# A change to a kernel

A Trainium2 kernel in Tile. Each change is traced through the code before it is run; then its result is given, and at the end why.

## The inputs

From the reference program:

~~~python
kernel_name = 'mk_macaron_d1_jaxref_r4_6a38c8'
~~~

The reference program's inputs, by name, type and shape:

~~~text
L0_attn_resid: float32 [2, 1024, 1024]
L0_attn_Wq: float32 [1024, 1024]
L0_attn_Wk: float32 [1024, 256]
L0_attn_Wv: float32 [1024, 256]
L0_attn_Wo: float32 [1024, 1024]
L0_ffn_gate_w: float32 [8, 1024]
L0_ffn_base_w: float32 [1024, 1024]
L0_ffn_base_b: float32 [1024]
L0_ffn_lora_A: float32 [8, 16, 1024]
L0_ffn_lora_B: float32 [8, 1024, 16]
~~~

## The kernel

This version passes the check below.

~~~python
from collections import deque
from contextlib import ExitStack
import concourse.bass as bass
import concourse.tile as tile
from concourse import bass_isa, mybir
from concourse.masks import make_identity
from concourse._compat import with_exitstack
FP = mybir.dt.float32
FPR = mybir.dt.float32r
HP = mybir.dt.float16
I32 = mybir.dt.int32
AF = mybir.ActivationFunctionType
ALU = mybir.AluOpType
AX = mybir.AxisListType
B, T, D = 2, 1024, 1024
NH, NKV, DH, GRP = 32, 8, 32, 4
E, R = 8, 16
P = 128
KB = D // P
NT = B * T // P
TPB = T // P
EPS = 1e-5
XS = 1024.0
MROW = 32768.0
NEG = 57344.0
LN_PSHIFT = 9.704060527839234
LOOK = 3
SKEW = 3
AHEAD = 5
SB, LB = 3, 2
PATTERNS = [
    ("aaapaaaapa", "pdpdpdpdpd"),
    ("aapaaaapaa", "pdppdpdpdp"),
    ("dadapdadad", "pdpdpdpdpd"),
]
@with_exitstack
def kernel_body(
    ctx: ExitStack,
    tc: tile.TileContext,
    x_in: bass.AP,
    wb_in: bass.AP,
    a_in: bass.AP,
    g_in: bass.AP,
    lb_in: bass.AP,
    bias_in: bass.AP,
    wq_in: bass.AP,
    wk_in: bass.AP,
    wv_in: bass.AP,
    wo_in: bass.AP,
    cos_in: bass.AP,
    sin_in: bass.AP,
    out: bass.AP,
):
    nc = tc.nc
    xf = x_in.rearrange("b t d -> (b t) d")
    of = out.rearrange("b t d -> (b t) d")
    const = ctx.enter_context(tc.tile_pool(name="const", bufs=1))
    wres = ctx.enter_context(tc.tile_pool(name="wres", bufs=1))
    small = ctx.enter_context(tc.tile_pool(name="small", bufs=SB))
    xp = ctx.enter_context(tc.tile_pool(name="xp", bufs=5))
    fpool = ctx.enter_context(tc.tile_pool(name="f32", bufs=2))
    hlp = ctx.enter_context(tc.tile_pool(name="hl", bufs=2))
    tp = ctx.enter_context(tc.tile_pool(name="tp", bufs=4))
    dram = ctx.enter_context(tc.tile_pool(name="dram", bufs=1, space=bass.MemoryType.DRAM))
    p_dense = ctx.enter_context(tc.tile_pool(name="p_dense", bufs=2, space=bass.MemoryType.PSUM))
    p_misc = ctx.enter_context(tc.tile_pool(name="p_misc", bufs=1, space=bass.MemoryType.PSUM))
    wsp = ctx.enter_context(tc.tile_pool(name="ws", bufs=3))
    rp = ctx.enter_context(tc.tile_pool(name="rp", bufs=1))
    stat = ctx.enter_context(tc.tile_pool(name="stat", bufs=1))
    p_s1 = ctx.enter_context(tc.tile_pool(name="p_s1", bufs=2, space=bass.MemoryType.PSUM))
    p_s2 = ctx.enter_context(tc.tile_pool(name="p_s2", bufs=2, space=bass.MemoryType.PSUM))
    p_av = ctx.enter_context(tc.tile_pool(name="p_av", bufs=1, space=bass.MemoryType.PSUM))
    ktp = ctx.enter_context(tc.tile_pool(name="kt", bufs=TPB + 1))
    vp = ctx.enter_context(tc.tile_pool(name="va", bufs=TPB + 1))
    ident = const.tile([P, P], FP)
    make_identity(nc, ident)
    negid = const.tile([P, P], HP)
    nc.gpsimd.tensor_scalar(negid, ident, NEG, 0.0, ALU.mult, ALU.add)
    cmask = const.tile([P, P], HP)
    nc.gpsimd.memset(cmask, 0.0)
    nc.gpsimd.affine_select(
        out=cmask, in_=cmask, compare_op=ALU.is_ge, fill=-NEG, base=0,
        pattern=[[-1, P]], channel_multiplier=1,
    )
    tri = const.tile([P, E, E], FP)
    nc.gpsimd.memset(tri, 1.0)
    nc.gpsimd.affine_select(
        out=tri, in_=tri, compare_op=ALU.is_gt, fill=0.0, base=0,
        pattern=[[1, E], [-1, E]], channel_multiplier=0,
    )
    mhalf = const.tile([P, 1], FP)
    nc.gpsimd.memset(mhalf, -0.5)
    half = const.tile([P, 1], FP)
    nc.gpsimd.memset(half, 0.5)
    pshift = const.tile([P, 1], FP)
    nc.gpsimd.memset(pshift, LN_PSHIFT)
    cosT = const.tile([P, TPB, DH // 2], FP)
    sinT = const.tile([P, TPB, DH], FP)
    bb = const.tile([P, D], FP)
    qst = [stat.tile([P, NH, P], HP, name=f"qst{j}") for j in range(2)]
    kst = stat.tile([P, NKV, P], HP)
    nc.gpsimd.memset(kst[:, :, 3 * DH : 3 * DH + 2], -MROW)
    nc.gpsimd.memset(kst[:, :, 3 * DH + 2 :], 0.0)
    xts, Ts = {}, {}
    pinned = [True]
    def pin(ins):
        if pinned[0]:
            tc.keep_in_program_order(ins)
    def load_x(t):
        xt = xp.tile([P, D], FP, name="xt")
        pin(nc.sync.dma_start(out=xt, in_=xf[bass.ts(t, P), :]))
        xts[t] = xt
    load_x(0)
    wb = wres.tile([P, 2, 2, KB, 512], HP)
    ag = wres.tile([P, 2, KB, P + E], HP)
    lbh = wres.tile([P, D], FPR)
    lbl = wres.tile([P, D], FPR)
    wstr = dram.tile([5, 2, P, 2, KB // 2, 512], HP)
    HK = KB // 2
    S, INV = {}, {}
    stream = deque()
    stage_ctx = ExitStack()
    stg = stage_ctx.enter_context(tc.tile_pool(name="stg", bufs=1))
    def piece(slot, srcs, h, eng):
        if slot is None:
            st = wsp.tile([P, HK, 512], FP, name="ws")
        elif slot >= 3:
            st = qst[slot - 3].rearrange("p h c -> p (h c)").bitcast(FP)
            st = st.rearrange("p (k n) -> p k n", n=512)
        else:
            st = stg.tile([P, HK, 512], FP, name=f"st{slot}")
        c = 0
        for src in srcs:
            n = src.shape[1]
            ins = eng.dma_start(
                out=st[:, :, c : c + n],
                in_=src[h * (D // 2) : (h + 1) * (D // 2), :].rearrange("(k p) n -> p k n", p=P),
            )
            pin(ins)
            c += n
        return st
    def pow2(aps, junk, name):
        am = small.tile([P, 2], FP, name="am")
        for j, (ap, jk) in enumerate(zip(aps, junk)):
            nc.scalar.activation(jk, ap, AF.Square, accum_out=am[:, j : j + 1])
        sq = small.tile([P, 1], FP, name="sq")
        nc.gpsimd.tensor_tensor(sq, am[:, 0:1], am[:, 1:2], ALU.add)
        ar = small.tile([P, 1], FP, name="ar")
        nc.gpsimd.partition_all_reduce(ar, sq, P, bass_isa.ReduceOp.max)
        nc.gpsimd.tensor_scalar(ar, ar, 2.0**-120, 2.0**120, ALU.max, ALU.min)
        nc.gpsimd.tensor_tensor(ar, ar, half, ALU.pow)
        e = small.tile([P, 1], FP, name="e")
        nc.vector.tensor_scalar(e.bitcast(I32), ar.bitcast(I32), 0x7F800000, None, ALU.bitwise_and)
        tag = "_".join(map(str, name))
        s = const.tile([P, 1], FP, name="s_" + tag)
        nc.vector.reciprocal(s, e)
        nc.vector.tensor_scalar(s, s, 16384.0, None, ALU.mult)
        inv = const.tile([P, 1], FP, name="i_" + tag)
        nc.gpsimd.tensor_scalar(inv, e, 1.0 / 16384.0, 0.0, ALU.mult, ALU.add)
        S[name], INV[name] = s, inv
    def split(hi, lo, src, s, k):
        if k % 4 == 3:
            nc.gpsimd.tensor_scalar(hi, src, s, 0.0, ALU.mult, ALU.add)
        else:
            nc.scalar.activation(hi, src, AF.Copy, scale=s)
        nc.vector.scalar_tensor_tensor(lo, src, s, hi, ALU.mult, ALU.subtract)
    def prep_base(n, sts):
        pow2(sts, [wb[:, n, 0, h * HK : (h + 1) * HK, :] for h in range(2)], ("b", n))
        for k in range(KB):
            split(wb[:, n, 0, k, :], wb[:, n, 1, k, :], sts[k // HK][:, k % HK, :], S["b", n], k)
        u = const.tile([P, 1], FP, name=f"uf{n}")
        nc.gpsimd.tensor_scalar(u, INV["b", n], 0.5 / XS, 0.0, ALU.mult, ALU.add)
        S["uf", n] = u
    def prep_gate(sts):
        pow2(sts, [ag[:, 0, h * HK : (h + 1) * HK, :] for h in range(2)], ("a",))
        for h in range(2):
            k = slice(h * HK, (h + 1) * HK)
            split(ag[:, 0, k], ag[:, 1, k], sts[h], S["a",], 0)
        cg = const.tile([P, 1], FP)
        nc.gpsimd.tensor_scalar(cg, INV["a",], 1.0 / XS, 0.0, ALU.mult, ALU.add)
        inva2 = const.tile([P, 1], FP)
        nc.gpsimd.tensor_scalar(inva2, INV["a",], 2.0, 0.0, ALU.mult, ALU.add)
        S["cg"], S["inva2"] = cg, inva2
    def prep_lora(st):
        for n in range(2):
            c = bass.ts(n, 512)
            nc.scalar.activation(lbh[:, c], st[:, c], AF.Copy, scale=S["b", n])
            nc.vector.scalar_tensor_tensor(
                lbl[:, c], st[:, c], S["b", n], lbh[:, c].bitcast(FP), ALU.mult, ALU.subtract
            )
        nc.scalar.mul(bb, bb, 0.5)
    KV = [wk_in, wv_in]
    CHUNKS = {
        2: (KV, [(("k",), 0, 256), (("v",), 256, 512)]),
        0: ([wq_in[:, 0:512]], [(("q", 0), 0, 512)]),
        1: ([wq_in[:, 512:1024]], [(("q", 1), 0, 512)]),
        3: ([wo_in[:, 0:512]], [(("o", 0), 0, 512)]),
        4: ([wo_in[:, 512:1024]], [(("o", 1), 0, 512)]),
    }
    staged, written = {}, set()
    def stage(ci, h, slot, eng):
        staged[ci, h] = piece(slot, CHUNKS[ci][0], h, eng)
    def prep_stream(ci, after, keep):
        parts = CHUNKS[ci][1]
        sts = [staged.pop((ci, h)) for h in range(2)]
        sps = []
        for h in range(2):
            sps.append(wsp.tile([P, 2, HK, 512], HP, name="ws"))
            if h == 0:
                for name, c0, c1 in parts:
                    pow2([st[:, :, c0:c1] for st in sts], [sps[0][:, j, :, c0:c1] for j in range(2)], name)
                    yield
            sp = sps[h]
            for k in range(HK):
                for name, c0, c1 in parts:
                    split(sp[:, 0, k, c0:c1], sp[:, 1, k, c0:c1], sts[h][:, k, c0:c1], S[name], k)
                yield
            nc.scalar.dma_start(out=wstr[ci, h], in_=sp)
            if keep:
                stream.append((ci, sp))
            if after[h]:
                stage(*after[h], nc.sync)
            yield True
    def prep_rest():
        yield from prep_stream(3, [(2, 1, 0), (0, 0, 1)], False)
        yield from prep_stream(4, [(0, 1, 2), None], False)
        yield from prep_stream(2, [None, (1, 0, 0)], True)
        for j in range(2):
            nc.gpsimd.memset(qst[j][:, :, 3 * DH :], 0.0)
        yield from prep_stream(0, [(1, 1, 1), None], True)
        yield from prep_stream(1, [None, None], True)
    def scales():
        for n in range(2):
            c = const.tile([P, 1], FP, name=f"cs{n}")
            nc.vector.scalar_tensor_tensor(
                c, INV["q", n], 2.0**26 / (DH**0.5), INV["k",], ALU.mult, ALU.mult
            )
            S["cs", n] = c
            u = const.tile([P, 1], FP, name=f"uo{n}")
            nc.vector.scalar_tensor_tensor(
                u, INV["v",], 1024.0, INV["o", n], ALU.mult, ALU.mult
            )
            S["uo", n] = u
    class Split:
        def __init__(self, n):
            self.hl = hlp.tile([P, 2 * D], HP, name="hl")
            self.tt = tp.tile([P, 2 * KB, P], HP, name="tt")
            self.n, self.done = n, 0
        def add(self, src, act=False):
            w, i = D // self.n, self.done
            src = src[:, i * w : (i + 1) * w]
            hi = self.hl[:, 2 * i * w : (2 * i + 1) * w]
            if act:
                nc.scalar.copy(hi, src)
            else:
                nc.gpsimd.tensor_scalar(hi, src, 1.0, 0.0, ALU.mult, ALU.add)
            nc.vector.tensor_tensor(self.hl[:, (2 * i + 1) * w : (2 * i + 2) * w], src, hi, ALU.subtract)
            m = 2 * KB // self.n
            pin(
                nc.sync.dma_start_transpose(
                    out=self.tt[:, i * m : (i + 1) * m, :], in_=self.hl[:, 2 * i * w : (2 * i + 2) * w]
                )
            )
            self.done += 1
        def high(self, k):
            m = KB // self.n
            return self.tt[:, k // m * 2 * m + k % m, :]
        def low(self, k):
            m = KB // self.n
            return self.tt[:, k // m * 2 * m + m + k % m, :]
    def layernorm(xt, act=False, n=1):
        st = small.tile([P, 2, 6], FP, name="bst")
        for c in range(2):
            nc.vector.bn_stats(st[:, c, :], xt[:, bass.ts(c, 512)])
        mv = small.tile([P, 2], FP, name="mv")
        nc.vector.bn_aggr(mv, st.rearrange("p a b -> p (a b)"))
        ve = small.tile([P, 1], FP, name="ve")
        nc.gpsimd.tensor_scalar(ve, mv[:, 1:2], EPS, None, ALU.add)
        r = small.tile([P, 1], FP, name="r")
        nc.gpsimd.tensor_tensor(r, ve, mhalf, ALU.pow)
        n1 = small.tile([P, 1], FP, name="n1")
        nc.vector.scalar_tensor_tensor(n1, ve, r, r, ALU.mult, ALU.mult)
        nc.vector.tensor_scalar(n1, n1, -0.5 * XS, 1.5 * XS, ALU.mult, ALU.add)
        rs = small.tile([P, 1], FP, name="rs")
        nc.vector.tensor_tensor(rs, n1, r, ALU.mult)
        nb = small.tile([P, 1], FP, name="nb")
        nc.vector.scalar_tensor_tensor(nb, mv[:, 0:1], -1.0, rs, ALU.mult, ALU.mult)
        xn = fpool.tile([P, D], FP, name="xn")
        sp = Split(n)
        for i in range(n):
            c = bass.ts(i, D // n)
            nc.scalar.activation(xn[:, c], xt[:, c], AF.Identity, bias=nb, scale=rs)
            sp.add(xn, act)
        return sp
    def dense(ps, tt, wsel, n=512, last=True):
        for k in range(KB):
            wh, wl = wsel(k)
            th, tl = tt.high(k), tt.low(k)
            nc.tensor.matmul(ps, lhsT=th, rhs=wh, start=(k == 0), stop=False)
            nc.tensor.matmul(ps, lhsT=th, rhs=wl, start=False, stop=False)
            nc.tensor.matmul(ps, lhsT=tl, rhs=wh, start=False, stop=(last and k == KB - 1))
            if k % 2 == 1:
                yield
    def prefetch(ci):
        halves = ((ci, 0), (ci, 1)) if ci is not None else ((3, 0), (4, 0), (3, 1))
        for ci, h in halves:
            w = wsp.tile([P, 2, HK, 512], HP, name="ws")
            nc.sync.dma_start(out=w, in_=wstr[ci, h])
            stream.append((ci, w))
    order = deque()
    def dense_streamed(ps, tt, ci):
        halves = []
        for h in range(2):
            c, w = stream.popleft()
            assert c == ci
            halves.append(w)
        def wsel(k):
            w = halves[k // (KB // 2)]
            return w[:, 0, k % (KB // 2), :], w[:, 1, k % (KB // 2), :]
        yield from dense(ps, tt, wsel)
        if order:
            prefetch(order.popleft())
    def ffn(xt, tt, done):
        psa = p_misc.tile([P, 512], FP, name="misc")
        yield from dense(psa[:, 0 : P + E], tt, lambda k: (ag[:, 0, k, :], ag[:, 1, k, :]))
        nc.gpsimd.tensor_tensor(xt, xt, bb, ALU.add)
        lg = small.tile([P, E], FP, name="lg")
        nc.scalar.activation(lg, psa[:, P : P + E], AF.Copy, scale=S["cg"])
        nv = small.tile([P, 1], FP, name="nv")
        nc.vector.tensor_reduce(nv, lg, AX.X, ALU.max, negate=True)
        ex = small.tile([P, E], FP, name="ex")
        nc.scalar.activation(ex, lg, AF.Exp, bias=nv)
        fe = lg.unsqueeze(1).to_broadcast([P, E, E])
        ee = lg.unsqueeze(2).to_broadcast([P, E, E])
        lw = small.tile([P, E, R], FP, name="lw", bufs=1)
        gt, eq = lw[:, :, 0:E], lw[:, :, E : 2 * E]
        nc.vector.tensor_tensor(gt, fe, ee, ALU.is_gt)
        nc.vector.tensor_tensor(eq, fe, ee, ALU.is_equal)
        nc.vector.tensor_tensor(eq, eq, tri, ALU.mult)
        nc.vector.tensor_tensor(gt, gt, eq, ALU.add)
        rk = small.tile([P, E], FP, name="rk")
        nc.vector.tensor_reduce(rk, gt, AX.X, ALU.add)
        nc.vector.scalar_tensor_tensor(ex, rk, 1.5, ex, ALU.is_lt, ALU.mult)
        sm = small.tile([P, 1], FP, name="sm")
        nc.vector.tensor_reduce(sm, ex, AX.X, ALU.add)
        nc.vector.reciprocal(sm, sm)
        nc.vector.tensor_scalar(ex, ex, sm, S["inva2"], ALU.mult, ALU.mult)
        nc.vector.tensor_tensor(
            lw, psa[:, 0:P].rearrange("p (e r) -> p e r", r=R),
            ex.unsqueeze(2).to_broadcast([P, E, R]), ALU.mult,
        )
        yield True
        psb = [None, None]
        lh = ll = None
        for n in range(2):
            ps = p_dense.tile([P, 512], FP, name="pd")
            psb[n] = ps
            yield from dense(
                ps, tt, lambda k: (wb[:, n, 0, k, :], wb[:, n, 1, k, :]), last=False
            )
            if n == 0:
                pst = p_misc.tile([P, 512], FP, name="misc")
                nc.tensor.transpose(pst[:, 0:P], lw.rearrange("p e r -> p (e r)"), ident)
                lh = small.tile([P, P], FPR, name="lh", bufs=LB)
                ll = small.tile([P, P], FPR, name="ll", bufs=LB)
                nc.scalar.copy(lh, pst[:, 0:P])
                nc.vector.tensor_tensor(ll, pst[:, 0:P], lh.bitcast(FP), ALU.subtract)
                yield
            c = bass.ts(n, 512)
            nc.tensor.matmul(ps, lhsT=lh, rhs=lbh[:, c], start=False, stop=False)
            nc.tensor.matmul(ps, lhsT=lh, rhs=lbl[:, c], start=False, stop=False)
            nc.tensor.matmul(ps, lhsT=ll, rhs=lbh[:, c], start=False, stop=True)
            nc.vector.scalar_tensor_tensor(xt[:, c], ps, S["uf", n], xt[:, c], ALU.mult, ALU.add)
            done(n)
            if n == 0:
                yield True
    def stage_a1(t):
        tt = layernorm(xts[t], t < 2)
        yield
        def done(n):
            if n == 1:
                Ts["x2", t] = layernorm(xts[t])
        yield from ffn(xts[t], tt, done)
        yield True
    def rope(ps, n, nh, i):
        qs = rp.tile([P, 16, DH], FP, name="qs")[:, 0:nh, :]
        nc.scalar.activation(qs, ps.rearrange("p (h d) -> p h d", d=DH), AF.Copy, scale=2.0**-23)
        t1 = rp.tile([P, 16, DH], FP, name="t1")[:, 0:nh, :]
        t2 = rp.tile([P, 16, DH], FP, name="t2")[:, 0:nh, :]
        H = DH // 2
        nc.vector.tensor_tensor(
            t1.rearrange("p h (a d) -> p (h a) d", a=2),
            qs.rearrange("p h (a d) -> p (h a) d", a=2),
            cosT[:, i, :].unsqueeze(1).to_broadcast([P, 2 * nh, H]), ALU.mult,
        )
        nc.gpsimd.tensor_tensor(
            t2[:, :, 0:H], qs[:, :, H:DH],
            sinT[:, i, 0:H].unsqueeze(1).to_broadcast([P, nh, H]), ALU.mult,
        )
        nc.gpsimd.tensor_tensor(
            t2[:, :, H:DH], qs[:, :, 0:H],
            sinT[:, i, H:DH].unsqueeze(1).to_broadcast([P, nh, H]), ALU.mult,
        )
        nc.vector.tensor_tensor(t1, t1, t2, ALU.add)
        return t1
    KT, VA, QS, CTX, CT = {}, {}, {}, {}, {}
    def kv_out(t, ps):
        i = t % TPB
        k1 = rope(ps[:, 0:256], 256, NKV, i)
        v32 = rp.tile([P, 16, DH], FP, name="qs")[:, 0:NKV, :]
        nc.scalar.activation(
            v32, ps[:, 256:512].rearrange("p (g d) -> p g d", d=DH), AF.Copy, scale=2.0**-20
        )
        va = vp.tile([P, NKV, 2 * DH + 1], HP, name="va")
        nc.gpsimd.memset(va[:, :, DH : DH + 1], 1.0)
        nc.scalar.copy(va[:, :, 0:DH], v32)
        nc.vector.tensor_tensor(va[:, :, DH + 1 :], v32, va[:, :, 0:DH], ALU.subtract)
        VA[t] = va
        ks = kst
        nc.scalar.copy(ks[:, :, 0:DH], k1)
        nc.vector.tensor_tensor(ks[:, :, DH : 2 * DH], k1, ks[:, :, 0:DH], ALU.subtract)
        nc.vector.tensor_copy(ks[:, :, 2 * DH : 3 * DH], ks[:, :, 0:DH])
        kt = ktp.tile([P, NKV, P], HP, name="kt")
        nc.sync.dma_start_transpose(out=kt, in_=ks.rearrange("p g c -> p (g c)"))
        KT[t] = kt
    def q_out(t, n, ps):
        qs = QS[t] = qst[t % 2]
        q1 = rope(ps, 512, 16, t % TPB)
        h = slice(n * 16, n * 16 + 16)
        nc.scalar.copy(qs[:, h, 0:DH], q1)
        nc.vector.tensor_tensor(qs[:, h, 2 * DH : 3 * DH], q1, qs[:, h, 0:DH], ALU.subtract)
        nc.vector.tensor_copy(qs[:, h, DH : 2 * DH], qs[:, h, 0:DH])
        ready[t] = n + 1
    def stage_a2(t):
        tt = Ts.pop(("x2", t))
        for ci in (2, 0, 1):
            ps = p_dense.tile([P, 512], FP, name="pd")
            yield from dense_streamed(ps, tt, ci)
            if ci == 2:
                kv_out(t, ps)
            else:
                q_out(t, ci, ps)
            yield True
    def first_a2(ts):
        tts = [Ts.pop(("x2", t)) for t in ts]
        for ci in (2, 0, 1):
            pss = [p_dense.tile([P, 512], FP, name="pd") for t in ts]
            for h in range(2):
                c, w = stream.popleft()
                assert c == ci
                for tt, ps in zip(tts, pss):
                    for k in range(HK):
                        kk = h * HK + k
                        th, tl = tt.high(kk), tt.low(kk)
                        nc.tensor.matmul(ps, lhsT=th, rhs=w[:, 0, k, :], start=(kk == 0), stop=False)
                        nc.tensor.matmul(ps, lhsT=th, rhs=w[:, 1, k, :], start=False, stop=False)
                        nc.tensor.matmul(ps, lhsT=tl, rhs=w[:, 0, k, :], start=False, stop=(kk == KB - 1))
                yield
            for t, ps in zip(ts, pss):
                if ci == 2:
                    kv_out(t, ps)
                else:
                    q_out(t, ci, ps)
    def qt_load(t, g):
        q = qtp.tile([P, GRP, P], HP, name="qt")
        nc.sync.dma_start_transpose(
            out=q, in_=QS[t][:, g * GRP : (g + 1) * GRP, :].rearrange("p h c -> p (h c)")
        )
        return q
    def unit_s1(t, g):
        b0 = t - t % TPB
        L = t - b0 + 1
        q = Ts.pop(("q1", (t, g)))
        mx = small.tile([P, TPB, GRP], FP, name="mx")
        for j in range(L):
            ps = p_s1.tile([P, GRP, P], FP, name="s1")
            diag = j == L - 1
            for h in range(GRP):
                nc.tensor.matmul(
                    ps[:, h, :], lhsT=q[0 : 3 * DH, h, :], rhs=KT[b0 + j][0 : 3 * DH, g, :],
                    start=(not diag or h == 0), stop=not diag,
                )
            if diag:
                nc.tensor.matmul(
                    ps, lhsT=negid, rhs=cmask.unsqueeze(1).to_broadcast([P, GRP, P]),
                    start=False, stop=True,
                )
            nc.vector.tensor_reduce(mx[:, j, :], ps, AX.X, ALU.max)
            yield
        if L > 1:
            m = small.tile([P, GRP], FP, name="m4")
            nc.vector.tensor_reduce(m, mx[:, 0:L, :].rearrange("p j h -> p h j"), AX.X, ALU.max)
        else:
            m = mx[:, 0, :]
        hs = slice(g * GRP, (g + 1) * GRP)
        mh = QS[t][:, hs, 3 * DH]
        ml = QS[t][:, hs, 3 * DH + 1]
        nc.vector.tensor_scalar(mh, m, 1.0 / MROW, None, ALU.mult)
        nc.vector.scalar_tensor_tensor(ml, m, 1.0 / MROW, mh, ALU.mult, ALU.subtract)
        Ts["q2", t, g] = qt_load(t, g)
    pend = deque()
    ready = {}
    slots = [0]
    avt = [None]
    def av_step():
        t, g, j, L, ph, pl = pend.popleft()
        if j == 0:
            avt[0] = p_av.tile([P, GRP, P], FP, name="av")
        av = avt[0]
        b0 = t - t % TPB
        va = VA[b0 + j]
        for h in range(GRP):
            nc.tensor.matmul(
                av[:, h, 0 : DH + 1], lhsT=pl[:, h, :], rhs=va[:, g, 0 : DH + 1],
                start=(j == 0 and h == 0), stop=False, skip_group_check=True,
            )
            nc.tensor.matmul(
                av[:, h, 0 : 2 * DH + 1], lhsT=ph[:, h, :], rhs=va[:, g, :],
                start=False, stop=(j == L - 1), skip_group_check=True,
            )
        if j == L - 1:
            o = pp.tile([P, GRP, 2 * DH + 1], FP, name="o", bufs=2)
            nc.scalar.copy(o, av[:, :, 0 : 2 * DH + 1])
            rc = small.tile([P, GRP], FP, name="rc")
            nc.vector.reciprocal(rc, o[:, :, DH])
            if t not in CTX:
                CTX[t] = fpool.tile([P, D], FP, name="xn")
            o2 = pp.tile([P, GRP, DH], FP, name="o2", bufs=1)
            nc.vector.tensor_tensor(o2, o[:, :, 0:DH], o[:, :, DH + 1 :], ALU.add)
            nc.vector.tensor_tensor(
                CTX[t][:, g * P : (g + 1) * P].rearrange("p (h d) -> p h d", d=DH),
                o2, rc.unsqueeze(2).to_broadcast([P, GRP, DH]), ALU.mult,
            )
            n = 4 if t == NT - 1 else 1
            if t not in CT:
                CT[t] = Split(n)
            while (CT[t].done + 1) * NKV <= (g + 1) * n:
                CT[t].add(CTX[t])
    def engines(t, g, j):
        i = t % TPB
        hi, lo = PATTERNS[0 if i < 4 else 1 if i < TPB - 1 or g < 5 else 2]
        n = slots[0] % 10
        return hi[n], lo[n]
    s2_ins = []
    def behind(g):
        while True:
            if len(s2_ins) > AHEAD:
                with tc.issue_after(s2_ins[-1 - AHEAD]):
                    v = next(g, 0)
            else:
                v = next(g, 0)
            if v == 0:
                return
            yield v
    def unit_s2(t, g):
        b0 = t - t % TPB
        L = t - b0 + 1
        q = Ts.pop(("q2", t, g))
        cs = S["cs", g // 4]
        for j in range(L):
            ps = p_s2.tile([P, GRP, P], FP, name="s2")
            ins = nc.tensor.matmul(
                ps.rearrange("p h k -> p (h k)"), lhsT=KT[b0 + j][:, g, :],
                rhs=q.rearrange("p h k -> p (h k)"), start=True, stop=True,
            )
            s2_ins.append(ins.ins)
            p32 = pp.tile([P, GRP, P], FP, name="p32", bufs=3)
            nc.scalar.activation(p32, ps, AF.Exp, bias=pshift, scale=cs)
            if j == L - 1:
                nc.gpsimd.affine_select(
                    out=p32, in_=p32, compare_op=ALU.is_ge, fill=0.0, base=0,
                    pattern=[[0, GRP], [1, P]], channel_multiplier=-1,
                )
            ph = pp.tile([P, GRP, P], HP, name="ph", bufs=4)
            pl = pp.tile([P, GRP, P], HP, name="pl", bufs=4)
            ph_eng, pl_eng = engines(t, g, j)
            if ph_eng == "a":
                nc.scalar.copy(ph, p32)
            elif ph_eng == "p":
                nc.gpsimd.tensor_scalar(ph, p32, 1.0, 0.0, ALU.mult, ALU.add)
            else:
                nc.vector.tensor_copy(ph, p32)
            eng = nc.gpsimd if pl_eng == "p" else nc.vector
            slots[0] += 1
            eng.tensor_tensor(pl, p32, ph, ALU.subtract)
            pend.append((t, g, j, L, ph, pl))
            while len(pend) > SKEW:
                av_step()
            yield
    def stage_c1(t):
        while t not in CT or CT[t].done < CT[t].n:
            av_step()
        tt = CT.pop(t)
        CTX.pop(t)
        xt = xts[t]
        for n in range(2):
            ps = p_dense.tile([P, 512], FP, name="pd")
            yield from dense_streamed(ps, tt, 3 + n)
            c = bass.ts(n, 512)
            nc.vector.scalar_tensor_tensor(xt[:, c], ps, S["uo", n], xt[:, c], ALU.mult, ALU.add)
            if n == 0:
                yield True
        Ts["x3", t] = layernorm(xt)
        yield True
    def last_c1():
        t = NT - 1
        xt, tt = xts[t], CT[t]
        ws = {}
        for ci, h in ((3, 0), (4, 0), (3, 1)):
            c, ws[ci, h] = stream.popleft()
        pss = [p_dense.tile([P, 512], FP, name="pd") for _ in range(2)]
        def part(n, k):
            w = ws[3 + n, k // HK]
            for a, b in ((tt.high, 0), (tt.high, 1), (tt.low, 0)):
                ins = nc.tensor.matmul(
                    pss[n], lhsT=a(k), rhs=w[:, b, k % HK, :],
                    start=(k == 0 and a == tt.high and b == 0),
                    stop=(k == KB - 1 and a == tt.low),
                )
            return ins
        for n in range(2):
            for k in range(HK):
                part(n, k)
                yield
            if n == 0:
                w = ws[4, 1] = wsp.tile([P, 2, HK, 512], HP, name="ws")
                nc.sync.dma_start(out=w, in_=wstr[4, 1])
        for k in range(HK, KB - 2):
            for n in range(2):
                part(n, k)
                yield
        while tt.done < tt.n:
            av_step()
        for n in range(2):
            for k in range(KB - 2, KB):
                last_c1_ins[0] = part(n, k)
            c = bass.ts(n, 512)
            nc.vector.scalar_tensor_tensor(xt[:, c], pss[n], S["uo", n], xt[:, c], ALU.mult, ALU.add)
        Ts["x3", t] = layernorm(xt, True, 4)
    last_c1_ins = [None]
    def stage_c2(t):
        xt = xts[t]
        def done(n):
            if t == NT - 1:
                c = bass.ts(n, 512)
                nc.sync.dma_start(out=of[bass.ts(t, P), c], in_=xt[:, c])
            elif n == 1:
                nc.sync.dma_start(out=of[bass.ts(t, P), :], in_=xt)
        yield from ffn(xt, Ts.pop(("x3", t)), done)
        xts.pop(t)
        if t + 5 < NT:
            load_x(t + 5)
        yield True
    def roundrobin(gens):
        gens = list(gens)
        while gens:
            for g in list(gens):
                try:
                    next(g)
                    yield
                except StopIteration:
                    gens.remove(g)
    agst = wsp.tile([P, 2, HK, P + E], FP, name="ws", padded_shape=[P, 2, HK, 256])
    for h in range(2):
        for src, c in ((a_in, slice(0, P)), (g_in, slice(P, P + E))):
            pin(
                nc.sync.dma_start(
                    out=agst[:, h, :, c],
                    in_=src[h * (D // 2) : (h + 1) * (D // 2), :].rearrange("(k p) n -> p k n", p=P),
                )
            )
    gst = [agst[:, h] for h in range(2)]
    b0 = [piece(None, [wb_in[:, 0:512]], h, nc.sync) for h in range(2)]
    load_x(1)
    a1 = [stage_a1(t) for t in range(3)]
    next(a1[0])
    prep_gate(gst)
    b1 = [piece(3 + h, [wb_in[:, 512:1024]], h, nc.sync) for h in range(2)]
    lst = xp.tile([P, D], FP, name="xt")
    pin(nc.sync.dma_start(out=lst, in_=lb_in))
    load_x(2)
    next(a1[1])
    pin(nc.sync.dma_start(out=bb, in_=bias_in.partition_broadcast(P)))
    prep_base(0, b0)
    stage(3, 0, 0, nc.scalar)
    stage(3, 1, 1, nc.scalar)
    prep_base(1, b1)
    prep_lora(lst)
    stage(4, 0, 2, nc.sync)
    stage(4, 1, 3, nc.sync)
    stage(2, 0, 4, nc.sync)
    next(a1[2])
    pin(nc.sync.dma_start(out=cosT, in_=cos_in.rearrange("(i p) d -> p i d", p=P)))
    pin(nc.sync.dma_start(out=sinT, in_=sin_in.rearrange("(i p) d -> p i d", p=P)))
    load_x(3)
    pinned[0] = False
    pr = prep_rest()
    def chunk(g):
        for end in g:
            yield
            if end:
                return
    def early():
        for t in (0, 0, 1, 1, 0, 1, 2, 2, 2):
            yield from chunk(a1[t])
    for _ in early():
        next(pr, None)
    f2 = first_a2([0, 1])
    for _ in range(3):
        while len(stream) < 2:
            next(pr)
        next(f2)
        while len(stream) < 1:
            next(pr)
        next(f2)
    for _ in f2:
        pass
    for _ in pr:
        pass
    scales()
    stage_ctx.close()
    pp = ctx.enter_context(tc.tile_pool(name="pp", bufs=2, reuse_waits="tile"))
    qtp = ctx.enter_context(tc.tile_pool(name="qt", bufs=7, reuse_waits="tile"))
    units = [(t, g) for t in range(NT) for g in range(NKV)]
    def chunks(gens, seq):
        for key in seq:
            g = gens.get(key)
            if g is None:
                continue
            for end in g:
                yield
                if end:
                    break
        for g in gens.values():
            for _ in g:
                yield
    SEQ = ["c2", "c2", "c2", "a2", "c1", "a2", "a1", "c1", "a2", "a1", "a1"]
    SEQ0 = ["c2", "c2", "c2", "a1", "a1", "a1", "a2", "c1", "a2", "c1", "a2"]
    def seq(t):
        return SEQ0 if t % TPB == 0 else SEQ
    def step_gens(t):
        gens = {}
        if 2 <= t + 1 < NT:
            gens["a2"] = stage_a2(t + 1)
        if 0 <= t - 1 < NT:
            gens["c1"] = stage_c1(t - 1)
        if t == 0:
            gens["a1"] = stage_a1(3)
            gens["a1b"] = stage_a1(4)
        elif 5 <= t + 2 < NT:
            gens["a1"] = stage_a1(t + 2)
        if 0 <= t - 2 < NT:
            gens["c2"] = stage_c2(t - 2)
        if t == NT - 1:
            gens["c2b"] = until(c2_last, 2)
        return gens
    c2_last = stage_c2(NT - 2)
    def until(g, n):
        for _ in range(n):
            for end in g:
                yield end
                if end:
                    break
    def streamed_order(t):
        if t == NT:
            return [None]
        left = {"a2": [2, 0, 1] if 2 <= t + 1 < NT else [], "c1": [3, 4] if 0 <= t - 1 < NT else []}
        return [left[k].pop(0) for k in seq(t) if left.get(k)]
    for t in range(0, NT + 1):
        order.extend(streamed_order(t))
    def qt1(u):
        if u < len(units):
            Ts["q1", units[u]] = qt_load(*units[u])
    def step(t):
        gens = step_gens(t)
        npieces = sum({"a1": 4 * 3 + 4, "a2": 15, "c1": 11, "c2": 4 * 3 + 4, "a1b": 16, "c2b": 10}[k] for k in gens)
        for k in ("a1", "a1b"):
            if k in gens:
                next(gens[k])
        dn = behind(chunks(gens, seq(t)))
        L = t % TPB + 1
        nslots = L * NKV
        done = 0
        slot = 0
        for g in range(NKV):
            u = t * NKV + g + LOOK
            s1 = unit_s1(*units[u]) if u < len(units) else iter(())
            if u + 1 < len(units) and units[u + 1][0] != t:
                while ready.get(t + 1, 0) < (1 if units[u + 1][1] < 4 else 2):
                    next(dn)
                    done += 1
            qt1(u + 1)
            for j, _ in enumerate(unit_s2(t, g)):
                next(s1, None)
                slot += 1
                if t == NT - 1 and g == NKV - 1 and j > SKEW:
                    for _ in range(3):
                        next(lc)
                while done < npieces * slot / nslots:
                    next(dn, None)
                    done += 1
            for _ in s1:
                pass
        for _ in dn:
            pass
    load_x(4)
    prefetch(order.popleft())
    qt1(0)
    for u in range(LOOK):
        qt1(u + 1)
        for _ in unit_s1(*units[u]):
            pass
    lc = last_c1()
    for t in range(NT):
        step(t)
    for _ in lc:
        pass
    with tc.issue_after(last_c1_ins[0].ins):
        for _ in c2_last:
            pass
    for _ in stage_c2(NT - 1):
        pass
_OUTS = [((2, 1024, 1024), "float32")]
def _rope_tables():
    import math
    import numpy as np
    f = np.float32
    idx = np.arange(0, DH, 2, dtype=f) / f(DH)
    freq = f(1.0 / (2.0 * math.pi)) * np.power(f(500000.0), -idx, dtype=f)
    factor, lo, hi, l0 = 32.0, 1.0, 4.0, 2048
    scaled = np.where(freq < f(lo / l0), freq / f(factor), freq)
    smooth = np.clip((f(l0) * freq - f(lo)) / f(hi - lo), f(0.0), f(1.0))
    mid = (f(1.0) - smooth) * (freq / f(factor)) + smooth * freq
    freq = np.where((freq >= f(lo / l0)) & (freq <= f(hi / l0)), mid, scaled)
    phase = (f(2.0 * math.pi) * np.arange(T, dtype=f))[:, None] * freq[None, :]
    cos, sin = np.cos(phase), np.sin(phase)
    return (
        np.ascontiguousarray(cos.astype(f)),
        np.ascontiguousarray(np.concatenate([-sin, sin], axis=-1).astype(f)),
    )
def kernel(**inputs):
    import numpy as _np
    import concourse.bacc as _bacc
    import concourse.tile as _tile
    from concourse import mybir as _mybir
    from concourse.bass_utils import run_bass_kernel_spmd as _run
    cos, sin = _rope_tables()
    lay = {
        "x": inputs["L0_attn_resid"],
        "wb": inputs["L0_ffn_base_w"].T,
        "la": inputs["L0_ffn_lora_A"].reshape(E * R, D).T,
        "gw": inputs["L0_ffn_gate_w"].T,
        "lb": inputs["L0_ffn_lora_B"].transpose(0, 2, 1).reshape(E * R, D),
        "bias": inputs["L0_ffn_base_b"],
        "wq": inputs["L0_attn_Wq"],
        "wk": inputs["L0_attn_Wk"],
        "wv": inputs["L0_attn_Wv"],
        "wo": inputs["L0_attn_Wo"],
        "cos": cos,
        "sin": sin,
    }
    nc = _bacc.Bacc("TRN2", target_bir_lowering=False, num_devices=1)
    arrays, args = {}, []
    for name, a in lay.items():
        a = _np.ascontiguousarray(a)
        arrays[f"in_{name}_dram"] = a
        args.append(nc.dram_tensor(f"in_{name}_dram", a.shape, _mybir.dt.from_np(a.dtype), kind="ExternalInput").ap())
    for i, (shape, dtype) in enumerate(_OUTS):
        dt = _mybir.dt.from_np(_np.dtype(dtype))
        args.append(nc.dram_tensor(f"out_{i}_dram", shape, dt, kind="ExternalOutput").ap())
    with _tile.TileContext(nc, schedule_with_timeline_sim=True) as tc:
        kernel_body(tc, *args)
    r = _run(nc, [arrays], core_ids=[0])
    got = tuple(r.results[0][f"out_{i}_dram"] for i in range(len(_OUTS)))
    return got[0]
~~~

## The check

Each version is built for the chip and then run in the instruction-level simulator with its race detector on. The run must end, and the outputs must be finite and agree with the reference within bounds. A version can fail by a data race, a semaphore race, a deadlock, NaN or inf, wrong values, a read of memory that it has not written, or a refusal by the build. The simulator fills memory that was never written with NaN and refuses most reads of bytes that still belong to an earlier tile. Tile gives a tile its slot at its first write; tiles of one tag take their slots in the order in which the code first writes them, while other ready work may be reordered; a deadlock over slots is found when the kernel is built.

## Change 1, to the kernel above

~~~diff
--- before.py
+++ after.py
@@ -24,9 +24,12 @@
 MROW = 32768.0
 NEG = 57344.0
 LN_PSHIFT = 9.704060527839234
+LATE = TPB
+ATT = [t for t in range(NT) if t != LATE] + [LATE]
 LOOK = 3
 SKEW = 3
 AHEAD = 5
+LOFF = 2
 SB, LB = 3, 2
 PATTERNS = [
     ("aaapaaaapa", "pdpdpdpdpd"),
@@ -106,9 +109,10 @@
     def pin(ins):
         if pinned[0]:
             tc.keep_in_program_order(ins)
+    late = {}
     def load_x(t):
         xt = xp.tile([P, D], FP, name="xt")
-        pin(nc.sync.dma_start(out=xt, in_=xf[bass.ts(t, P), :]))
+        pin(nc.sync.dma_start(out=xt, in_=late["x"] if t == LATE and late else xf[bass.ts(t, P), :]))
         xts[t] = xt
     load_x(0)
     wb = wres.tile([P, 2, 2, KB, 512], HP)
@@ -302,8 +306,7 @@
             if k % 2 == 1:
                 yield
     def prefetch(ci):
-        halves = ((ci, 0), (ci, 1)) if ci is not None else ((3, 0), (4, 0), (3, 1))
-        for ci, h in halves:
+        for h in range(2):
             w = wsp.tile([P, 2, HK, 512], HP, name="ws")
             nc.sync.dma_start(out=w, in_=wstr[ci, h])
             stream.append((ci, w))
@@ -380,6 +383,9 @@
         def done(n):
             if n == 1:
                 Ts["x2", t] = layernorm(xts[t])
+                if t == LATE:
+                    late["x"] = dram.tile([P, D], FP, name="xlate")
+                    nc.sync.dma_start(out=late["x"], in_=xts.pop(t))
         yield from ffn(xts[t], tt, done)
         yield True
     def rope(ps, n, nh, i):
@@ -431,6 +437,9 @@
         nc.vector.tensor_tensor(qs[:, h, 2 * DH : 3 * DH], q1, qs[:, h, 0:DH], ALU.subtract)
         nc.vector.tensor_copy(qs[:, h, DH : 2 * DH], qs[:, h, 0:DH])
         ready[t] = n + 1
+        if t == LATE and n == 1:
+            late["q"] = dram.tile([P, NH, P], HP, name="qlate")
+            nc.sync.dma_start(out=late["q"], in_=qs)
     def stage_a2(t):
         tt = Ts.pop(("x2", t))
         for ci in (2, 0, 1):
@@ -472,19 +481,29 @@
         L = t - b0 + 1
         q = Ts.pop(("q1", (t, g)))
         mx = small.tile([P, TPB, GRP], FP, name="mx")
-        for j in range(L):
+        for j in reversed(range(L)):
             ps = p_s1.tile([P, GRP, P], FP, name="s1")
             diag = j == L - 1
+            off = diag and L > LOFF
+            pem = diag and not off
             for h in range(GRP):
                 nc.tensor.matmul(
                     ps[:, h, :], lhsT=q[0 : 3 * DH, h, :], rhs=KT[b0 + j][0 : 3 * DH, g, :],
-                    start=(not diag or h == 0), stop=not diag,
+                    start=(not pem or h == 0), stop=not pem,
                 )
-            if diag:
+            if pem:
                 nc.tensor.matmul(
                     ps, lhsT=negid, rhs=cmask.unsqueeze(1).to_broadcast([P, GRP, P]),
                     start=False, stop=True,
                 )
+            if off:
+                sm = pp.tile([P, GRP, P], FP, name="sm", bufs=1)
+                nc.scalar.copy(sm, ps)
+                nc.gpsimd.affine_select(
+                    out=sm, in_=sm, compare_op=ALU.is_ge, fill=-3.0e38, base=0,
+                    pattern=[[0, GRP], [-1, P]], channel_multiplier=1,
+                )
+                ps = sm
             nc.vector.tensor_reduce(mx[:, j, :], ps, AX.X, ALU.max)
             yield
         if L > 1:
@@ -531,10 +550,8 @@
                 CTX[t][:, g * P : (g + 1) * P].rearrange("p (h d) -> p h d", d=DH),
                 o2, rc.unsqueeze(2).to_broadcast([P, GRP, DH]), ALU.mult,
             )
-            n = 4 if t == NT - 1 else 1
-            if t not in CT:
-                CT[t] = Split(n)
-            while (CT[t].done + 1) * NKV <= (g + 1) * n:
+            if g == NKV - 1:
+                CT[t] = Split(1)
                 CT[t].add(CTX[t])
     def engines(t, g, j):
         i = t % TPB
@@ -588,7 +605,7 @@
                 av_step()
             yield
     def stage_c1(t):
-        while t not in CT or CT[t].done < CT[t].n:
+        while t not in CT:
             av_step()
         tt = CT.pop(t)
         CTX.pop(t)
@@ -602,54 +619,19 @@
                 yield True
         Ts["x3", t] = layernorm(xt)
         yield True
-    def last_c1():
-        t = NT - 1
-        xt, tt = xts[t], CT[t]
-        ws = {}
-        for ci, h in ((3, 0), (4, 0), (3, 1)):
-            c, ws[ci, h] = stream.popleft()
-        pss = [p_dense.tile([P, 512], FP, name="pd") for _ in range(2)]
-        def part(n, k):
-            w = ws[3 + n, k // HK]
-            for a, b in ((tt.high, 0), (tt.high, 1), (tt.low, 0)):
-                ins = nc.tensor.matmul(
-                    pss[n], lhsT=a(k), rhs=w[:, b, k % HK, :],
-                    start=(k == 0 and a == tt.high and b == 0),
-                    stop=(k == KB - 1 and a == tt.low),
-                )
-            return ins
-        for n in range(2):
-            for k in range(HK):
-                part(n, k)
-                yield
-            if n == 0:
-                w = ws[4, 1] = wsp.tile([P, 2, HK, 512], HP, name="ws")
-                nc.sync.dma_start(out=w, in_=wstr[4, 1])
-        for k in range(HK, KB - 2):
-            for n in range(2):
-                part(n, k)
-                yield
-        while tt.done < tt.n:
-            av_step()
-        for n in range(2):
-            for k in range(KB - 2, KB):
-                last_c1_ins[0] = part(n, k)
-            c = bass.ts(n, 512)
-            nc.vector.scalar_tensor_tensor(xt[:, c], pss[n], S["uo", n], xt[:, c], ALU.mult, ALU.add)
-        Ts["x3", t] = layernorm(xt, True, 4)
-    last_c1_ins = [None]
     def stage_c2(t):
         xt = xts[t]
         def done(n):
-            if t == NT - 1:
+            if t == LATE:
                 c = bass.ts(n, 512)
                 nc.sync.dma_start(out=of[bass.ts(t, P), c], in_=xt[:, c])
             elif n == 1:
                 nc.sync.dma_start(out=of[bass.ts(t, P), :], in_=xt)
         yield from ffn(xt, Ts.pop(("x3", t)), done)
         xts.pop(t)
-        if t + 5 < NT:
-            load_x(t + 5)
+        for u in {LATE - 1: (t + 5, t + 6), NT - 5: (LATE,), LATE: ()}.get(t, (t + 5,)):
+            if u < NT:
+                load_x(u)
         yield True
     def roundrobin(gens):
         gens = list(gens)
@@ -720,82 +702,107 @@
     scales()
     stage_ctx.close()
     pp = ctx.enter_context(tc.tile_pool(name="pp", bufs=2, reuse_waits="tile"))
-    qtp = ctx.enter_context(tc.tile_pool(name="qt", bufs=7, reuse_waits="tile"))
-    units = [(t, g) for t in range(NT) for g in range(NKV)]
-    def chunks(gens, seq):
-        for key in seq:
-            g = gens.get(key)
-            if g is None:
-                continue
-            for end in g:
+    qtp = ctx.enter_context(tc.tile_pool(name="qt", bufs=5, reuse_waits="tile"))
+    units = [(t, g) for t in ATT for g in range(NKV)]
+    gens = {}
+    def flush(_):
+        while pend:
+            av_step()
+        yield True
+    STAGES = {"a1": stage_a1, "a2": stage_a2, "c1": stage_c1, "c2": stage_c2, "av": flush}
+    SIZE = {"a1": 5.3, "a2": 5, "c1": 5.5, "c2": 5.3, "av": 0}
+    def chunks(p):
+        for key in p:
+            if key not in gens:
+                gens[key] = STAGES[key[0]](key[1])
+            for end in gens[key]:
                 yield
                 if end:
                     break
-        for g in gens.values():
-            for _ in g:
-                yield
-    SEQ = ["c2", "c2", "c2", "a2", "c1", "a2", "a1", "c1", "a2", "a1", "a1"]
-    SEQ0 = ["c2", "c2", "c2", "a1", "a1", "a1", "a2", "c1", "a2", "c1", "a2"]
-    def seq(t):
-        return SEQ0 if t % TPB == 0 else SEQ
-    def step_gens(t):
-        gens = {}
-        if 2 <= t + 1 < NT:
-            gens["a2"] = stage_a2(t + 1)
-        if 0 <= t - 1 < NT:
-            gens["c1"] = stage_c1(t - 1)
-        if t == 0:
-            gens["a1"] = stage_a1(3)
-            gens["a1b"] = stage_a1(4)
-        elif 5 <= t + 2 < NT:
-            gens["a1"] = stage_a1(t + 2)
-        if 0 <= t - 2 < NT:
-            gens["c2"] = stage_c2(t - 2)
-        if t == NT - 1:
-            gens["c2b"] = until(c2_last, 2)
-        return gens
-    c2_last = stage_c2(NT - 2)
-    def until(g, n):
-        for _ in range(n):
-            for end in g:
-                yield end
-                if end:
-                    break
-    def streamed_order(t):
-        if t == NT:
-            return [None]
-        left = {"a2": [2, 0, 1] if 2 <= t + 1 < NT else [], "c1": [3, 4] if 0 <= t - 1 < NT else []}
-        return [left[k].pop(0) for k in seq(t) if left.get(k)]
-    for t in range(0, NT + 1):
-        order.extend(streamed_order(t))
+    NORMAL = "c2 c2 c2 a2 c1 a2 a1 c1 a2 a1 a1"
+    SEQS = {
+        2: "a2 c2 c2 c2 c1 c1 a2 a2",
+        LATE: "c2 c2 c2 av a1 a2 a2 c1 a2 c1 a1 a1",
+        LATE + 1: "c2 a2 a2 a1 a2 a1 a1",
+        LATE + 2: "c2- c2- a2 c1 a2 a1 c1 a2 a1 a1",
+        NT - 2: "c2 c2 a2 c1 a2 c1 a2",
+        NT - 1: "c2- c2 c1 c2 c1 c2",
+    }
+    def plan(s):
+        if s == 0:
+            return [("a1", 3)] * 3 + [("a1", 4)] * 3
+        if s == NT:
+            return (
+                [("c2", NT - 2)] * 2 + [("av", s)] + [("c1", NT - 1)] * 2
+                + [("c2", NT - 2)] + [("c1", LATE)] * 2
+                + [("c2", NT - 1)] * 3 + [("c2", LATE)] * 3
+            )
+        tile = {
+            "a2": s + 1 if 2 <= s + 1 < NT else None,
+            "a1": s + 2 if 5 <= s + 2 < NT else None,
+            "c1": s - 1 if s - 1 != LATE else None,
+            "c2": s - 2 if s >= 2 else None,
+            "c2-": s - 3,
+            "av": s,
+        }
+        return [(k[:2], tile[k]) for k in SEQS.get(s, NORMAL).split() if tile[k] is not None]
+    plans = [plan(s) for s in range(NT + 1)]
+    for p in plans:
+        left = {}
+        for k, t in p:
+            if k in ("a2", "c1"):
+                order.append(left.setdefault((k, t), [2, 0, 1] if k == "a2" else [3, 4]).pop(0))
     def qt1(u):
         if u < len(units):
             Ts["q1", units[u]] = qt_load(*units[u])
-    def step(t):
-        gens = step_gens(t)
-        npieces = sum({"a1": 4 * 3 + 4, "a2": 15, "c1": 11, "c2": 4 * 3 + 4, "a1b": 16, "c2b": 10}[k] for k in gens)
-        for k in ("a1", "a1b"):
-            if k in gens:
-                next(gens[k])
-        dn = behind(chunks(gens, seq(t)))
-        L = t % TPB + 1
-        nslots = L * NKV
+    def look(u):
+        qt1(u + 1)
+        return unit_s1(*units[u]) if u < len(units) else iter(())
+    def step(s):
+        p = plans[s]
+        for k, t in p:
+            if k == "a1" and t in xts and (k, t) not in gens:
+                gens[k, t] = stage_a1(t)
+                next(gens[k, t])
+        npieces = sum(SIZE[k] for k, _ in p)
+        dn = behind(chunks(p))
+        if s == LATE:
+            t = ATT[s]
+            while ready.get(t, 0) < 1:
+                next(dn)
+            u = s * NKV
+            qt1(u)
+            for i in range(LOOK):
+                for _ in look(u + i):
+                    next(dn, None)
+                    next(dn, None)
+            for _ in dn:
+                pass
+            return
+        t = s if s < NT else LATE
+        pos = ATT.index(t) * NKV
+        if s == NT:
+            npieces = 10
+        nslots = (t % TPB + 1) * NKV
         done = 0
         slot = 0
         for g in range(NKV):
-            u = t * NKV + g + LOOK
-            s1 = unit_s1(*units[u]) if u < len(units) else iter(())
-            if u + 1 < len(units) and units[u + 1][0] != t:
-                while ready.get(t + 1, 0) < (1 if units[u + 1][1] < 4 else 2):
-                    next(dn)
-                    done += 1
-            qt1(u + 1)
-            for j, _ in enumerate(unit_s2(t, g)):
+            u = pos + g + LOOK
+            if s == NT - 1 and g == 3:
+                QS[LATE] = qst[LATE % 2]
+                nc.sync.dma_start(out=QS[LATE], in_=late["q"])
+            s1 = iter(())
+            if s != LATE - 1 or g < NKV - LOOK:
+                if u + 1 < len(units) and units[u + 1][0] != t and s != LATE - 1 and s < NT - 1:
+                    while ready.get(units[u + 1][0], 0) < (1 if units[u + 1][1] < 4 else 2):
+                        next(dn)
+                        done += 1
+                if s != LATE - 1 or g < NKV - LOOK - 1:
+                    qt1(u + 1)
+                s1 = unit_s1(*units[u]) if u < len(units) else iter(())
+            for _ in unit_s2(t, g):
                 next(s1, None)
                 slot += 1
-                if t == NT - 1 and g == NKV - 1 and j > SKEW:
-                    for _ in range(3):
-                        next(lc)
                 while done < npieces * slot / nslots:
                     next(dn, None)
                     done += 1
@@ -807,19 +814,10 @@
     prefetch(order.popleft())
     qt1(0)
     for u in range(LOOK):
-        qt1(u + 1)
-        for _ in unit_s1(*units[u]):
+        for _ in look(u):
             pass
-    lc = last_c1()
-    for t in range(NT):
-        step(t)
-    for _ in lc:
-        pass
-    with tc.issue_after(last_c1_ins[0].ins):
-        for _ in c2_last:
-            pass
-    for _ in stage_c2(NT - 1):
-        pass
+    for s in range(NT + 1):
+        step(s)
 _OUTS = [((2, 1024, 1024), "float32")]
 def _rope_tables():
     import math
~~~

### Trace

1. The diff, hunk by hunk.
- Constants: `LATE = TPB` = 8, `ATT` = 0..7, 9..15, 8; `LOFF = 2`.
- `load_x`: tile 8 may come from DRAM tile `late["x"]`.
- `prefetch`: always two halves, tag "ws".
- `stage_a1`: tile 8's `xt` is saved to "xlate" and popped.
- `q_out`: `qst[0]` is saved to "qlate".
- `unit_s1`: j reversed; for L > 2 the diagonal goes to `sm` (pool pp, 2 KiB) and is masked on GPSIMD.
- `av_step`, `stage_c1`: one `Split(1)` at g = 7.
- `last_c1` removed; `stage_c2` changes which x tiles it loads.
- "qt" bufs 7 to 5; plans, `chunks`, `flush` and `step` replace the old schedule.

2. Unit indices. For s = 7, g = 4, u = 56+4+3 = 63 is (7,7), and g ≥ 5 looks at nothing. At s = 8, u = 64 is (9,0). At s = 9, `pos` = 8·8 = 64. At s = 15, `pos` = 112. At s = 16, t = 8 and `pos` = 120, ending at unit 127. Every unit gets one s1 and one s2.

3. x tiles, tag "xt", 5 slots. `load_x(8)` runs at the end of c2(3), s = 5, when `late` is empty, so it reads `xf`. a1(8) runs in s = 6 and pops it after `late["x"]` is written. c2(5) loads 10, c2(6) loads 11, and c2(7) loads 12 and 13: live 9..13, five. c2(11) reloads 8 in s = 13: live 12, 13, 14, 15, 8. This fits, and "xlate" is written before it is read.

4. Does `late["q"]` hold what t = 8 needs? It is written after `q_out(8, 1)` from all of `qst[0]`, zero padding included. At s = 15, g = 3, it returns into `qst[0]`, last used by t = 14, whose s1 units ended in s = 14. The q1 loads read only columns 0..95 usefully (`q[0 : 3 * DH]`), and the two statistic columns are rewritten before the q2 load. `qt1(120)` comes at g = 4, after the reload in code. Closed.

5. "qt" with 5 slots: before unit g the live tiles are q2(g), q2(g+1), q2(g+2), q1(g+3); `qt1(u + 1)` makes five. q2(g+3) is written after s1(g+3) has read q1(g+3), which returns a slot. It fits. In bytes, qt shrinks 2·1024 and `sm` adds 4·128·4 = 2048: zero change.

6. `sm` mask: queries lie on partitions, keys on the last axis; `[[0, GRP], [-1, P]]` with multiplier 1 keeps p − k ≥ 0. ScalarE copies PSUM to SBUF, and GPSIMD touches only SBUF, as the Trainium skill's PSUM page requires. -3.0e38 is finite in fp32. Each head's matmul uses start and stop in its own columns of the bank. For a non-accumulating matmul, start clears bits but not data, so the earlier heads survive.

7. Stream order. Plan 8 gives a2, a2, c1, a2, c1: 2, 0, 3, 1, 4, and the consumers run in that order. Each plan holds three a2 or none, and two c1 of one tile (s = 16: 15, then 8). The `assert c == ci` holds.

8. "kt" and "va" have 9 slots: 0..8 fill them, 9..15 reuse those of 0..6, and 8 keeps its own. At s = 8, `flush` precedes a2(9). In s = 16 the budget of 10 pieces stays inside c2(14)'s first two chunks (5 + 6), so `flush` and c1(8) run after all units, and `while t not in CT` cannot empty `pend`.

9. "tt", 4 slots. s = 14 uses x3(12), x2(15), CT(13), then x3(13), and s = 16 uses x3(14), CT(15), CT(8), then x3(15): at most four at once. s = 10 stays within four too. These close.

10. FFN chunks are now interleaved differently. Where does `ffn` cut? Chunk 1 ends at the `yield True` after `lw` is filled. Chunk 2 runs the first dense, then `nc.tensor.transpose(pst[:, 0:P], lw...)`. Chunk 3 is the rest. So a tile that has done only chunk 1 still owns `lw`, declared `name="lw", bufs=1`: one slot.

11. Plans by hand. s = 3, NORMAL: c2 ×3 together, a1's chunks later with no other ffn between: safe. s = 8: c2(6) ×3, then a1(10) ×3: safe. s = 14: c2(12) does two chunks, so its `lw` is consumed, and the third is in s = 15: safe.
s = 9: `LATE + 1: "c2 a2 a2 a1 a2 a1 a1"` runs one chunk of c2(7), then all three of a1(11). c2(7)'s chunk 2 comes in s = 10 by `"c2- c2- ..."`, since s − 3 = 7. `for _ in dn` ends step 9, so a1(11) is written in full before c2(7) resumes.

12. Could a1(11)'s `lw` write just wait for c2(7)'s transpose to be scheduled early? That transpose writes `pst`, a "misc" tile in `p_misc`, `bufs=1`. The "misc" first writes in code order are: psa c2(7), psa a1(11), pst a1(11), pst c2(7). Tiles of one tag are first written in that order, so pst c2(7) comes after psa a1(11).

13. psa a1(11) frees its slot only after its last reader, the `tensor_tensor` that multiplies `psa[:, 0:P]` into `lw`. That and the earlier `gt`, `eq` writes need the `lw` slot, which c2(7) holds until its transpose. The transpose needs the "misc" slot, behind psa a1(11) and pst a1(11). The latter is itself a transpose of a1(11)'s `lw`. The circle closes: lw(11) → transpose(7) → pst(7) → psa(11) released → lw(11).

14. Does the old schedule have such an interleave? `early()` runs 0, 0, 1, 1, 0, 1: two chunks before switching, so `lw` is consumed each time. `until(c2_last, 2)` also stops after two. The new single chunk at s = 9 is the only break of that pattern.

15. Forecast: arithmetic, masks and saved state hold up. The one fault is the slot cycle of steps 11 to 13. It depends only on code order and one-slot tags, so every schedule meets it, and it should be found as a deadlock when the kernel is built, before any value is computed.

Verdict before the run: it deadlocks (chance of passing: 6 in 100).

### Result

The version deadlocked.

~~~text
DeadlockException: Deadlock detected!
Tile xt_13823 (needed by I-13824, InstDMACopy from kernel.py::115) is waiting for a slot of tag 'xt' (without tag= or offset=, a tile's tag is its name) of pool 'xp' (bufs=5); all of that tag's slots are held by xt_10873, xt_12329, xt_13821, xt_5513, xt_8909.
Tile lw_13213 (needed by I-13214, InstTensorTensor from kernel.py::340) is waiting for a slot of tag 'lw' (without tag= or offset=, a tile's tag is its name) of pool 'small' (bufs=1); all of that tag's slots are held by lw_12866.
Tile ws_13920 (needed by I-13921, InstDMACopy from kernel.py::311) is waiting for a slot of tag 'ws' (without tag= or offset=, a tile's tag is its name) of pool 'ws' (bufs=3); all of that tag's slots are held by ws_13318, ws_13320, ws_13918.
Tile pd_13639 (needed by I-13640, InstMatmult from kernel.py::303) is waiting for a slot of tag 'pd' (without tag= or offset=, a tile's tag is its name) of pool 'p_dense' (bufs=2); all of that tag's slots are held by pd_13357, pd_13465.
Tile o2_13997 (needed by I-13998, InstTensorTensor from kernel.py::548) is waiting for a slot of tag 'o2' (without tag= or offset=, a tile's tag is its name) of pool 'pp' (bufs=1); all of that tag's slots are held by o2_13847.
Tile av_14332 (needed by I-14333, InstMatmult from kernel.py::532) is waiting for a slot of tag 'av' (without tag= or offset=, a tile's tag is its name) of pool 'p_av' (bufs=1); all of that tag's slots are held by av_14191.
Tile o_14276 (needed by I-14277, InstTensorCopy from kernel.py::542) is waiting for a slot of tag 'o' (without tag= or offset=, a tile's tag is its name) of pool 'pp' (bufs=2); all of that tag's slots are held by o_13993, o_14124.
Tile ph_14369 (needed by I-14371, InstTensorCopy from kernel.py::595) is waiting for a slot of tag 'ph' (without tag= or offset=, a tile's tag is its name) of pool 'pp' (bufs=4); all of that tag's slots are held by ph_14187, ph_14229, ph_14264, ph_14328.
[cut]
~~~

## Trying a fix

Steps 11 to 13 found it. The message's `lw_13213`, waiting at line 340, is the tile of a1(11); its only slot is held by `lw_12866`, that of c2(7). The other waits shown, such as `xt_13823` behind unfinished c2(7), are consistent with that circle; the list is cut.

~~~diff
--- before.py
+++ after.py
@@ -724,6 +724,6 @@
         2: "a2 c2 c2 c2 c1 c1 a2 a2",
         LATE: "c2 c2 c2 av a1 a2 a2 c1 a2 c1 a1 a1",
-        LATE + 1: "c2 a2 a2 a1 a2 a1 a1",
-        LATE + 2: "c2- c2- a2 c1 a2 a1 c1 a2 a1 a1",
+        LATE + 1: "c2 c2 a2 a2 a1 a2 a1 a1",
+        LATE + 2: "c2- a2 c1 a2 a1 c1 a2 a1 a1",
         NT - 2: "c2 c2 a2 c1 a2 c1 a2",
         NT - 1: "c2- c2 c1 c2 c1 c2",
~~~

c2(7) now transposes its `lw` before a1(11) writes one, so neither `lw` nor "misc" can close the circle. Only `lh` and `ll` of c2(7) stay live across a1(11), and `LB` = 2 slots hold both tiles' copies. The third chunk still opens step 10 and loads x tiles 12 and 13 before a1(12). Stream order is unchanged. The remaining risk is a fault in the late steps, such as the reload of `qst[0]`, that the deadlock hid. Chance of passing: 82 in 100.

The patched version passed the check.

The run confirms the new order of chunks for the check; the patched version was not run on a chip. The patch cures the fault and adds no wait of its own. It gives up only the split of tile 7's first two chunks over steps 9 and 10. A second `lw` slot, if room were made for it in SBUF, would be another place to mend, untried. "Only `lh` and `ll` of c2(7) stay live" is false: its "tt" and "xt" tiles stay live too.

## Why change 1 failed

The deciding rule is the check's own statement that tiles of one tag are first written in code order: with one slot, a tile cannot overtake an earlier one of its tag that still waits. The starting kernel was protected by `"c2", "c2", "c2"` together in `SEQ` and `SEQ0`, the first two chunks of each tile run together in `early()`, and `until(c2_last, 2)`.

On a chip. The build stops while the instructions are being ordered, so no program exists and nothing reaches a chip.

The trace in hindsight. Steps 10 to 13 decided it, and they hold. The "misc" edge is not among the printed lines of the message and rests on the code; the run of the patched version, which changes only the two plan strings, bears out that the interleave is the fault, without singling out that edge.

Step 7 is false in "Each plan holds three a2 or none, and two c1 of one tile": plans 0 and 9 hold no c1. The step's own parenthesis already covers plan 16, which holds two each of tiles 15 and 8. The order of streamed weights is unaffected.

The patched version keeps the saved query and x tiles, the `sm` mask and five "qt" slots, so its run settles those doubts of steps 3 to 6 for the simulator. No second fault showed.

To carry over. When a change reorders generator chunks that share single-slot tags, list at each switch which one-slot tile is still held. Check whether its releasing instruction needs another one-slot tag whose earlier tile, in code order, belongs to the generator that runs in between. A tag with more slots can close the same circle once live tiles hold all of them.
